# A change to a kernel

A Trainium2 kernel in raw Bass. Each change is traced through the code before it is run; then its result is given, and at the end why.

## The inputs

The reference program's inputs, by name, type and shape:

~~~text
x: float32 [2, 512, 128]
ctx_1024: float32 [2, 77, 128]
mask_BxS2_ik0: int32 [2, 77]
L0_xattn_Wq: float32 [128, 128]
L0_xattn_Wk: float32 [128, 128]
L0_xattn_Wv: float32 [128, 128]
L0_xattn_Wo: float32 [128, 128]
L0_ffn_ln1_w: float32 [128]
L0_ffn_ln1_b: float32 [128]
L0_ffn_q_w: float32 [128, 128]
L0_ffn_q_b: float32 [128]
L0_ffn_k_w: float32 [128, 128]
L0_ffn_k_b: float32 [128]
L0_ffn_v_w: float32 [128, 128]
L0_ffn_v_b: float32 [128]
L0_ffn_o_w: float32 [128, 128]
L0_ffn_o_b: float32 [128]
L0_ffn_ln2_w: float32 [128]
L0_ffn_ln2_b: float32 [128]
L0_ffn_router_w: float32 [128, 16]
L0_ffn_fc1_w: float32 [16, 128, 512]
L0_ffn_fc1_b: float32 [16, 512]
L0_ffn_fc2_w: float32 [16, 512, 128]
L0_ffn_fc2_b: float32 [16, 128]
L1_xattn_Wq: float32 [128, 512]
L1_xattn_Wk: float32 [128, 512]
L1_xattn_Wv: float32 [128, 512]
L1_xattn_Wo: float32 [512, 128]
L1_xattn_bo: float32 [128]
L1_ffn_Wqkv: float32 [384, 128]
L1_ffn_bqkv: float32 [384]
L1_ffn_Wo: float32 [128, 128]
L1_ffn_bo: float32 [128]
L1_ffn_g1: float32 [128]
L1_ffn_be1: float32 [128]
L1_ffn_g2: float32 [128]
L1_ffn_be2: float32 [128]
L1_ffn_Wg: float32 [8, 128]
L1_ffn_W1: float32 [8, 128, 512]
L1_ffn_b1: float32 [8, 512]
L1_ffn_W2: float32 [8, 512, 128]
L1_ffn_b2: float32 [8, 128]
L2_xattn_Wq: float32 [1024, 128]
L2_xattn_Wk: float32 [1024, 128]
L2_xattn_Wv: float32 [1024, 128]
L2_xattn_Wu: float32 [128, 1024]
L2_xattn_bu: float32 [128]
L2_xattn_qn_w: float32 [64]
L2_xattn_qn_b: float32 [64]
L2_xattn_kn_w: float32 [64]
L2_xattn_kn_b: float32 [64]
L2_ffn_norm1_w: float32 [128]
L2_ffn_norm2_w: float32 [128]
L2_ffn_wq: float32 [128, 128]
L2_ffn_wk: float32 [128, 128]
L2_ffn_wv: float32 [128, 128]
L2_ffn_wo: float32 [128, 128]
L2_ffn_router_w: float32 [128, 8]
L2_ffn_sh_gate: float32 [128, 256]
L2_ffn_sh_up: float32 [128, 256]
L2_ffn_sh_down: float32 [256, 128]
L2_ffn_e_gate: float32 [8, 128, 256]
L2_ffn_e_up: float32 [8, 128, 256]
L2_ffn_e_down: float32 [8, 256, 128]
L3_xattn_Wq: float32 [1024, 128]
L3_xattn_Wk: float32 [1024, 128]
L3_xattn_Wv: float32 [1024, 128]
L3_xattn_Wo: float32 [128, 1024]
L3_xattn_bo: float32 [128]
L3_ffn_gate_v: float32 [8, 128]
L3_ffn_gate_g: float32 [8]
L3_ffn_gate_b: float32 [8]
L3_ffn_w1_v: float32 [8, 512, 128]
L3_ffn_w1_g: float32 [8, 512]
L3_ffn_b1: float32 [8, 512]
L3_ffn_w2_v: float32 [8, 128, 512]
L3_ffn_w2_g: float32 [8, 128]
L3_ffn_b2: float32 [8, 128]
~~~

## The kernel

This version passes the check below. Parts that the changes do not touch are left out, as marked.

~~~python
from contextlib import ExitStack
import numpy as np
import concourse.bass as bass
from concourse import mybir
ALU = mybir.AluOpType
ACT = mybir.ActivationFunctionType
F32 = mybir.dt.float32
BF16 = mybir.dt.bfloat16
I32 = mybir.dt.int32
AX_X = mybir.AxisListType.X
P = 128
B = 2
S = 512
TB = S // P
NT = B * TB
KV = 77
# ... lines 17 to 19 left out
FMIN = float(np.finfo(np.float32).min)
MASKED = 3.3895313892515355e38
ONES_IN_PAIRS = 1.0 + 127 / 65536
HALF, CHUNKS = 8 * KV, 5
CHUNKED = CHUNKS * P
XATTN = [
    dict(G=1, H=16, dh=8, mask=True, qk_norm=False, bias=False),
    dict(G=4, H=8, dh=64, mask=False, qk_norm=False, bias=True),
    dict(G=8, H=16, dh=64, mask=False, qk_norm=True, bias=True),
    dict(G=8, H=16, dh=64, mask=False, qk_norm=False, bias=True),
]
MOE = [
    dict(E=16, C=4, act=ACT.Gelu, W=1028),
    dict(E=8, C=4, act=ACT.Relu, W=1028),
    dict(E=8, C=2, act=ACT.Silu, W=768),
    dict(E=8, C=4, act=ACT.Silu, W=1028),
]
# ... lines 37 to 42 stand in the diff
    p = np.arange(P)
    f = np.float32
    return {
        "ident": np.eye(P, dtype=f),
# ... lines 47 to 50 left out
        "firstness": np.broadcast_to(16.0 - np.arange(16, dtype=f), (P, 16)),
# ... lines 52 to 54 left out
        "places": np.broadcast_to(np.arange(1, P + 1, dtype=f), (P, P)),
        "queue": np.broadcast_to(np.arange(E0, dtype=f) * CAPACITY - 1, (P, E0)),
    }
def layout(inp):
    col = lambda v: v.reshape(-1, 1)
    row = lambda v: np.broadcast_to(v.reshape(1, -1), (P, v.size))
# ... lines 61 to 120 left out
    out.append(np.concatenate([inp[m + "w1_v"].transpose(0, 2, 1), down(inp[m + "w2_v"].transpose(0, 2, 1)), bias(inp[m + "b1"])], 2))
    return out
def cuts(at):
    return [at[n][0] + at[n][2] for n in ("x0_wo", "m0_b2", "m1_b2", "m2_router", "m3_b2")]
# ... lines 125 to 131 stand in the diff
            return ctx.enter_context(nc.sbuf_tensor(name, shape, dt))
        def sem(name):
            return ctx.enter_context(nc.semaphore(name))
        def sems(names):
            return [sem(n) for n in names.split()]
        ends = cuts(at)
        held = sb("held", [P, ends[-1]])
        def w(name, lo=0, hi=None):
            a, r, c = at[name]
            return held[0:r, a + lo:a + (c if hi is None else hi)]
        x_res = sb("x_res", [P, NT * P])
        r_res = sb("r_res", [P, NT * P])
        xT_all = sb("xT_all", [P, NT * P])
        keys_of_tokens = sb("keys_of_tokens", [P, B * 16 * KV])
        values_out_all = sb("values_out_all", [P, B * 2 * CHUNKED])
        wexp = sb("wexp", [P, 2, 1028])
        mask_i = sb("mask_i", [P, B, 4 * KV], I32)
        stats = sb("stats", [P, NT, 6])
        mv = sb("mv", [P, NT, 2])
        var = sb("var", [P, 4, 16])
        rstd = sb("rstd", [P, 4, 16])
        small = sb("small", [P, 4, 64])
# ... lines 154 to 160 stand in the diff
        act_pad = sb("act_pad", [P, 4])
        psum = ctx.enter_context(nc.psum_tensor("psum", [P, 8 * BANK], F32))
        def bank(n, lo, hi, rows=P):
            return psum[0:rows, n * BANK + lo:n * BANK + hi]
# ... lines 165 to 173 left out
        X = take(dict(qT=8192, E=4 * CHUNKED, PT=3 * CHUNKED, sq=2048, xn=NT * P))
# ... lines 175 to 187 left out
        U = take(dict(P=16 * S, q=8 * S, k=8 * S, v0=TB * HS * 32, top=32, mp=48, rest=16, xn=S, lg=NT * 16, gap=32,
# ... lines 189 to 204 left out
        M = take(dict(h=2 * 2048, s=2048, w2n=1024, s2=8 * P, diag=8 * P, gv=P, gwT=8, ga=P, gb=P, gc=P,
                      m12=256, pre=256, tot=16, mk=256, gT=NT * P, gates=NT * 16))
        logits, xn_moe = U["lg"], values_out_all[:, 1280:1280 + NT * P]
        gates = M["gates"].rearrange("p (t e) -> p t e", t=NT)
        gatesT = M["gT"][0:16, :]
        rows3 = arena[:, 0:8192].rearrange("p (e n) -> p e n", e=8)
# ... lines 211 to 217 stand in the diff
        in_held = [sem(f"in_held{n}") for n in range(5)]
        dve_step, pool_step = sems("dve_step pool_step")
        x_stat, x_rstd, x_xn, x_xTp, x_xT = sems("x_stat x_rstd x_xn x_xTp x_xT")
        kn_ps, kn_ok, kT_ps, k_ps, v_ps, k_own, v_own = sems("kn_ps kn_ok kT_ps k_ps v_ps k_own v_own")
        ksq_ok, kvar_ok, krstd_ok = sems("ksq_ok kvar_ok krstd_ok")
        q_nat, centred = sems("q_nat centred")
        qsq_ok, qvar_ok, qrstd_ok, qn_ok, qnT_ps, qT_ok = sems("qsq_ok qvar_ok qrstd_ok qn_ok qnT_ps qT_ok")
        a_ps, a_ok, w_ps, w_ok, vw_ps, vw_ok, pads_ok, bias_ok, ext_ok = sems(
            "a_ps a_ok w_ps w_ok vw_ps vw_ok pads_ok bias_ok ext_ok")
        sc_ps, e_sub, e_exp, e_inv, e_mul, pT_ps, pT_ok, y_ps, x_done = sems(
            "sc_ps e_sub e_exp e_inv e_mul pT_ps pT_ok y_ps x_done")
        a_stat, a_rstd, h0_ok, b_xn, s_xTp, s_xT, qkv_ps = sems(
            "a_stat a_rstd h0_ok b_xn s_xTp s_xT qkv_ps")
        ones_set, wide_set, pj_ps, hi_ok, v_in_ok = sems("ones_set wide_set pj_ps hi_ok v_in_ok")
        k_split, q_split, n_in = sems("k_split q_split n_in")
        part_out = [sem(f"part_out{n}") for n in range(B)]
        rep_in = [sem(f"rep_in{n}") for n in range(4)]
        top_in = [sem(f"top_in{n}") for n in range(2)]
        us_ps, us_ok, ut_ps, ut_ok, uo_ps, ov_ok, top_ok = sems("us_ps us_ok ut_ps ut_ok uo_ps ov_ok top_ok")
        t_ccT, t_ccS, t_y = sems("t_ccT t_ccS t_y")
        m_stat, m_rstd, m_xn, m_xTp, m_xT, lg_ps, lg_ok = sems("m_stat m_rstd m_xn m_xTp m_xT lg_ps lg_ok")
        g_sub, g_exp, g_m, g_loc, gate_ok, gT_ps, gT_ok, b2_ps, b2_ok = sems(
            "g_sub g_exp g_m g_loc gate_ok gT_ps gT_ok b2_ps b2_ok")
        w_in = [sem(f"w_in{n}") for n in range(2)]
        h_ps, h_ok, sg_ok, h2_ok, ye_ps, acc_ok, w2n_ok = sems("h_ps h_ok sg_ok h2_ok ye_ps acc_ok w2n_ok")
# ... lines 243 to 251 stand in the diff
        block = ctx.enter_context(nc.Block())
        def tile(i, j):
            return bass.ds(i * P + j * S, P)
        class Steps:
            def __init__(self, eng, semaphore):
                self.eng, self.sem, self.base, self.n, self.i, self.per = eng, semaphore, 0, 0, None, 0
# ... lines 258 to 262 left out
            def then(self, instruction):
                self.n += 1
                instruction.then_inc(self.sem, 1)
                at = self.base + self.n
                self.eng.wait_ge(self.sem, at if self.i is None else self.i * self.per + at)
# ... lines 268 to 306 left out
        def block_done(eng, n):
            if n == 0:
                eng.wait_ge(in_x, 16)
            elif n % 2:
                eng.wait_ge(x_done, 2 + NT * (n // 2 + 1))
            elif n == 2:
                eng.wait_ge(d_done, 1)
            elif n == 4:
                eng.wait_ge(f_done, 1)
            else:
                eng.wait_ge(acc_ok, 2 + KB[n // 2])
        def held_in(eng, n):
            eng.wait_ge(in_held[n], 16)
# ... lines 320 to 392 left out
        def group_loaded(eng, u, x):
            eng.wait_ge(rep_in[x % 4], 96 * (2 * u + x // 4 + 1))
        def top_loaded(eng, u, x):
            eng.wait_ge(top_in[x % 2], 64 * (4 * u + x // 2 + 1))
        def split_stored(eng, u, b):
            eng.wait_ge(part_out[b], 96 * (u + 1))
# ... lines 399 to 401 left out
        def run_queues(eng, *lagged):
            def steps(e, k, i):
                for do, ahead in lagged:
# ... lines 405 to 415 stand in the diff
            n = MOE[l]["E"] + (l == 2)
            def pair(e0, more):
                for side in range(2):
# ... lines 419 to 436 left out
            with eng.Fori(0, trips - 1) as i:
# ... lines 438 to 445 left out
        def _(sp):
            sp.dma_start(x_res[:, :].rearrange("p (t d) -> p t d", d=P),
                         x.rearrange("(t p) d -> p t d", p=P)).then_inc(in_x, 16)
            first = 0
            for n, end in enumerate(ends):
                sp.dma_start(held[:, first:end], packed[:, first:end]).then_inc(in_held[n], 16)
# ... lines 452 to 457 stand in the diff
                sp.dma_start(wexp[:, side:side + 1, 0:W], src).then_inc(w_in[side], 16)
# ... lines 459 to 464 stand in the diff
                sp.dma_start(dst, D["y"][:, side * P:(side + 1) * P].unsqueeze(1)).then_inc(d_stored[side], 16)
# ... lines 466 to 471 stand in the diff
                for n, (k_ready, k_at, q_ready, q_at) in enumerate(((hi_ok, first, hi_ok, first + 1),
                                                                    (k_split, first, q_split, first),
                                                                    (k_split, first + 1, q_split, first + 1))):
                    sp.wait_ge(k_ready, k_at)
                    sp.dma_start(parts_k[u, b, n].rearrange("(p n) t -> p n t", n=3),
                                 k_parts[:, n, :].unsqueeze(1).broadcast_to([P, 3, S])).then_inc(part_out[b], 16)
                    sp.wait_ge(q_ready, q_at)
                    sp.dma_start(q_rows[:, n, :], q_parts[:, n, :]).then_inc(part_out[b], 16)
            def load_group(u, x):
                b, g = divmod(x, 4)
                if x >= 4:
                    sp.wait_ge(ut_ps, t_count(u, "keys", 8 * (x - 4) + 7, 1))
                for n in range(3):
                    rows = slice(24 * n, 24 * n + 24)
                    sp.dma_start(k_ring[rows, x % 4, :, :],
                                 parts_k[u, b, n].rearrange("(h e) t -> e h t", e=24)[:, 4 * g:4 * g + 4, :])\
                      .then_inc(rep_in[x % 4], 16)
                    sp.dma_start(q_ring[rows, x % 4, :, :],
                                 parts_q[u, b].rearrange("(h e) t -> e h t", e=24)[:, 4 * g:4 * g + 4, :])\
                      .then_inc(rep_in[x % 4], 16)
            def load_top(u, x):
                sp.wait_ge(ut_ok, t_count(u, "top", x))
                for j in range(4):
                    sp.dma_start(q_ring[ROWS:ROWS + 3, x % 4, j, :], top_row[3 * j:3 * j + 3, x % 2, :]).then_inc(top_in[x % 2], 16)
            def selfattn(u):
                store_split(u, 0)
                sp.wait_ge(ones_set, u + 1)
                split_stored(sp, u, 0)
                for x in range(4):
                    load_group(u, x)
                for x in range(GROUPS):
                    load_top(u, x)
                    if x == 1:
                        store_split(u, 1)
                        split_stored(sp, u, 1)
                    if 1 <= x < 5:
                        load_group(u, x + 3)
                    if x == 1:
                        for side in range(2):
                            if u == 0:
                                load0(side, side)
                            else:
                                load(2, side, side)
            selfattn(0)
            sp.wait_ge(uo_ps, 4 * 2 * GROUPS)
            for side in range(2, 4):
# ... lines 518 to 527 stand in the diff
                n = MOE[l]["E"] + (l == 2)
                sp.wait_ge(ye_ps, 2 + KB[l])
                if l == 2:
                    selfattn(1)
# ... lines 532 to 534 left out
                with sp.Fori(0, (n - 2) // 2) as i:
                    for side in range(2):
                        sp.wait_ge(ye_ps, i * 4 + (2 + KB[l] + 2 * side + 2))
                        load(l, i * 2 + (side + 2), side)
                if n % 2:
                    sp.wait_ge(ye_ps, 2 + KB[l] + 2 * (n - 2))
                    load(l, n - 1, 0)
            block_done(sp, 8)
            sp.dma_start(out.rearrange("(t p) d -> p t d", p=P),
                         x_res[:, :].rearrange("p (t d) -> p t d", d=P)).then_inc(stored, 16)
            sp.wait_ge(stored, 16)
        @block.gpsimd
        def _(pool):
# ... lines 548 to 590 left out
            def xattn(l):
                L = XATTN[l]
                all_tokens(x_stat, l + 1, x_rstd)
                if L["bias"]:
                    pool.wait_ge(x_xn, B * (l + 1))
                    x3 = x_res[:, :].rearrange("p (t d) -> p t d", d=P)
                    pool.tensor_tensor(x3, x3, w(f"x{l}_bo").unsqueeze(1).broadcast_to([P, NT, P]), ALU.add).then_inc(bias_ok, 1)
# ... lines 598 to 604 left out
                for n in range(HALVES[l]):
# ... lines 606 to 616 left out
                    inv = small[:, n % 4, 16:24].unsqueeze(2).broadcast_to([P, 8, KV])
                    pool.tensor_tensor(e, e, inv, ALU.mult).then_inc(e_mul, 1)
            def selfattn(u):
# ... lines 620 to 637 left out
                        pool.memset(U["v1"], 1.0).then_inc(wide_set, 1)
                    if x == 1:
                        split_keys(u, 1)
                        split_queries(u, 1)
# ... lines 642 to 653 stand in the diff
                pool.wait_ge(n_max, 2)
                gv = small[0:8, 0, 33:34]
                step.then(pool.tensor_tensor(gv, gv, half[0:8, 0:1], ALU.pow))
                pool.tensor_tensor(gv, gv, w("m3_gate_g"), ALU.mult).then_inc(n_pow, 1)
# ... lines 658 to 662 left out
            def experts3():
                pool.wait_ge(n_s2, 2)
                with pool.Fori(0, 4) as i:
                    for side in range(2):
                        pool.wait_ge(w_in[side], i * 16 + 16 * (WB[3][side] + 1))
                        carry(5 + side)
                        pool.tensor_copy(s1_now[:, side, :], s1_all[:, bass.ds(i * 8 + side * 4, 4)])
                        pool.tensor_tensor(w2n[:, side, :].rearrange("p (c d) -> p c d", d=P),
                                           wexp[:, side, 512:1024].rearrange("p (c d) -> p c d", d=P),
                                           M["s2"][:, bass.ds(i * 256 + side * P, P)].unsqueeze(1).broadcast_to([P, 4, P]),
# ... lines 673 to 693 left out
        def _(act):
# ... lines 695 to 738 left out
            def xattn(l):
# ... lines 740 to 769 left out
                for n in range(HALVES[l] + TURN):
                    at = FIRST_HALF[l] + n
                    if n < HALVES[l]:
                        act.wait_ge(e_sub, at + 1)
                        e = E4[l][:, n % 4, 0:HALF]
                        act.activation(e, e, ACT.Exp, scale=1.0 if L["mask"] else dh ** -0.5).then_inc(e_exp, 1)
# ... lines 776 to 878 left out
            def gating(l):
                E_ = MOE[l]["E"]
                if l in (0, 2):
                    act.wait_ge(g_sub, [1, 0, 2][l])
                    act.activation(M["gc"][:, 0:NT * E_], M["gc"][:, 0:NT * E_], ACT.Exp).then_inc(g_exp, 1)
# ... lines 884 to 888 left out
                if l == 2:
                    act.wait_ge(g_sub, 3)
                    act.activation(M["gc"][:, 0:NT * E_], M["gc"][:, 0:NT * E_], ACT.Exp).then_inc(g_exp, 1)
                if l != 2:
                    turned_gates(l)
            def turned_gates(l):
                E_ = MOE[l]["E"]
                act.wait_ge(gT_ps, [1, 2, 0, 3][l])
                act.activation(gatesT[0:E_, :], psum[0:E_, GB[l] * BANK:(GB[l] + 2) * BANK], ACT.Copy).then_inc(gT_ok, 1)
            def experts(l):
# ... lines 899 to 935 left out
            def norms3():
                held_in(act, 4)
                block_done(act, 7)
                act.activation(M["gv"][0:8, :], w("m3_gate_v"), ACT.Square, accum_out=small[0:8, 0, 32:33]).then_inc(n_gv, 1)
                act.wait_ge(n_gvT, 1)
                act.activation(M["gwT"], bank(7, 0, 8), ACT.Copy).then_inc(n_gv, 1)
            def norm_rows3():
                for n in range(2):
                    act.wait_ge(n_row, n + 1)
                    act.activation(M["s2"][:, n * BANK:(n + 1) * BANK], bank(4 + n, 0, BANK), ACT.Copy).then_inc(n_s2, 1)
            def experts0():
                def activate(e, side, i):
                    act.wait_ge(d_H, e + 1)
                    act.wait_ge(w0_in[side], i * 16 + 16)
                    for c in range(4):
                        last = act.activation(D["h"][:, side % 2 * BANK + c * P:side % 2 * BANK + (c + 1) * P],
# ... lines 952 to 961 left out
            for l in range(4):
# ... lines 963 to 971 left out
                if l:
                    experts(l)
# ... lines 974 to 977 left out
        def _(dve):
            step = Steps(dve, dve_step)
            dve.sem_inc(h2_ok, 4)
            dve.sem_inc(acc_ok, 2)
            dve.sem_inc(d_xe, 2)
            dve.sem_inc(x_done, 2)
# ... lines 984 to 989 stand in the diff
                mask = mask_f.rearrange("p (b n) -> p b n", b=B).unsqueeze(2).broadcast_to([P, B, 2, 4 * KV])
                dve.tensor_scalar(ext, mask, 1.0, MASKED, ALU.subtract, ALU.mult).then_inc(ext_ok, 1)
            def carry(j):
                dve.memset(small[:, j, 63:64], 0.0)
            def moments(src, done, rms=False, eps=EPS_LN, tiles=range(NT)):
# ... lines 995 to 1001 left out
                mean, v, out_ = mv[:, lo:hi, 0:1], mv[:, lo:hi, 1:2], var[:, 0, lo:hi].unsqueeze(2)
# ... lines 1003 to 1007 left out
            def scaled(dst, src, rms=False, done=None, tiles=range(NT), to=0):
                for t in tiles:
                    a = slice(t * P, (t + 1) * P)
                    at = slice((t - to) * P, (t - to + 1) * P)
# ... lines 1012 to 1020 left out
            def wide(v, n=TB):
                return v.unsqueeze(1).broadcast_to([P, n, P])
# ... lines 1023 to 1042 left out
            def own_keys(l):
                keys = prepared(l)[0]
                if l == 0:
                    dve.wait_ge(k_ps, 1)
                    for b in range(B):
                        dve.tensor_tensor(heads_of(keys[:, b * 2 * HALF:(b + 1) * 2 * HALF]),
                                          bank(7, b * KV, (b + 1) * KV).unsqueeze(1).broadcast_to([P, HS, KV]),
                                          w("headmask").unsqueeze(2).broadcast_to([P, HS, KV]), ALU.mult).then_inc(k_own, 1)
# ... lines 1051 to 1086 left out
            def xattn(l):
# ... lines 1088 to 1136 left out
                for n in range(HALVES[l] + ADD):
# ... lines 1138 to 1147 left out
                    if n < HALVES[l]:
                        dve.wait_ge(sc_ps, at + 1)
                        step.then(dve.tensor_reduce(part(n, 0), scores_of(n), AX_X, ALU.max))
# ... lines 1151 to 1154 left out
                    if 1 <= n <= HALVES[l]:
                        dve.wait_ge(e_exp, at)
                        step.then(dve.tensor_reduce(part(n - 1, 1), weights_of(n - 1), AX_X, ALU.add))
# ... lines 1158 to 1168 left out
            def self_moments(u, b):
# ... lines 1170 to 1178 left out
                step.then(last)
                v = mv[:, lo:hi, 1:2]
                dve.tensor_scalar(var[:, 0, lo:hi].unsqueeze(2), v, EPS_LN, None, ALU.add)
# ... lines 1182 to 1187 stand in the diff
                for t in batch(b):
                    last = dve.tensor_scalar(xn_self[:, (t - b * TB) * P:(t - b * TB + 1) * P], x_res[:, t * P:(t + 1) * P],
                                             mv[:, t, 0:1], rstd[:, 1, t:t + 1], ALU.subtract, ALU.mult)
                last.then_inc(b_xn, 1)
            def self_values(u, b, n):
# ... lines 1193 to 1200 left out
                if u == 0:
                    v_b = w("s0_v_b").rearrange("p (h d) -> p h d", d=DS).unsqueeze(1).broadcast_to([P, TB, HS, DS])
# ... lines 1203 to 1205 left out
            def selfattn(u):
                l = 2 * u
                def maximum(a):
# ... lines 1209 to 1214 left out
                    dve.tensor_reduce(top[:, x % 2, qt, j:j + 2], src, AX_X, ALU.max, negate=True).then_inc(us_ok, 1)
                def normalise(x):
# ... lines 1217 to 1219 left out
                    inv = small[:, 2 + x % 2, 0:16].rearrange("p (t j) -> p t j", t=TB).unsqueeze(3)
                    dve.wait_ge(us_ps, s_count(u, "values", x))
                    step.then(dve.reciprocal(inv, src[:, :, :, DS:DS + 1]))
                    dve.tensor_tensor(c_self[:, b * TB:(b + 1) * TB, g, :, :], src[:, :, :, 0:DS],
                                      inv.broadcast_to([P, TB, 4, DS]), ALU.mult).then_inc(us_ok, 1)
# ... lines 1225 to 1236 left out
                def routed(b):
                    E_ = MOE[l]["E"]
# ... lines 1239 to 1266 left out
            def experts_input(l, src):
                dve.wait_ge(m_rstd, MOE_AT[l] + 1)
                if l == 1:
                    scaled(src, src)
                    step.then(dve.tensor_tensor(tiles(src[:, :]), tiles(src[:, :]), wide(w("h_g1"), NT), ALU.mult))
                    for b in range(B):
                        a = src[:, b * S:(b + 1) * S]
                        dve.tensor_tensor(tiles(a), tiles(a), wide(w("h_be1")), ALU.add).then_inc(m_xn, 1)
                else:
                    scaled(xn_moe, src, done=m_xn)
                E_ = MOE[l]["E"]
                dve.wait_ge(lg_ps, l // 2 + 1)
                src = bank(XT[l] + 2, 0, NT * E_)
                if l == 3:
                    dve.tensor_tensor(logits[:, 0:NT * E_].rearrange("p (t e) -> p t e", e=E_),
                                      src.rearrange("p (t e) -> p t e", e=E_),
                                      w("m3_gate_b").unsqueeze(1).broadcast_to([P, NT, E_]), ALU.add).then_inc(lg_ok, 1)
                else:
                    dve.tensor_copy(logits[:, 0:NT * E_], src).then_inc(lg_ok, 1)
# ... lines 1286 to 1290 left out
            def two_token():
# ... lines 1292 to 1312 left out
                dve.tensor_tensor(s4, s4, top.unsqueeze(2).broadcast_to([P, 2, 2, 16]), ALU.subtract).then_inc(t1_e, 1)
# ... lines 1314 to 1332 left out
            def norms3():
# ... lines 1334 to 1336 left out
                dve.tensor_scalar(M["gv"][0:8, :], w("m3_gate_v"), small[0:8, 0, 33:34], None, ALU.mult).then_inc(n_pow, 1)
# ... lines 1338 to 1341 left out
                        last = dve.tensor_scalar(M["diag"][:, e * P:(e + 1) * P], w("ident"), s2_col[:, e:e + 1], None, ALU.mult)
                    last.then_inc(n_diag, 1)
            def top_mask(dst, src, n, shape):
# ... lines 1345 to 1350 left out
                step.then(dve.tensor_reduce(first, dst, AX_X, ALU.max))
                step.then(dve.tensor_tensor(dst, dst, bc(first), ALU.is_equal))
            def gating(l):
                E_ = MOE[l]["E"]
                shape = [P, NT, E_]
                n = NT * E_
                bc = lambda v: v.unsqueeze(2).broadcast_to(shape)
                t3 = lambda v: v[:, 0:n].rearrange("p (t e) -> p t e", e=E_)
                LG, ga, gb, gc = t3(logits), t3(M["ga"]), t3(M["gb"]), t3(M["gc"])
                G_ = gates[:, :, 0:E_]
# ... lines 1361 to 1366 left out
                elif l == 3:
                    top_mask(ga, LG, 0, shape)
                    step.then(dve.scalar_tensor_tensor(M["gc"][:, 0:n], M["ga"][:, 0:n], FMIN, logits[:, 0:n], ALU.mult, ALU.add))
                    top_mask(gb, gc, 1, shape)
                    dve.tensor_tensor(G_, ga, gb, ALU.add).then_inc(gate_ok, 1)
                else:
                    m1, m2 = (M["m12"][:, k * n:k * n + n] for k in range(2))
                    top_mask(t3(m1), LG, 0, shape)
                    step.then(dve.scalar_tensor_tensor(M["gc"][:, 0:n], m1, FMIN, logits[:, 0:n], ALU.mult, ALU.add))
# ... lines 1376 to 1378 left out
                    step.then(dve.tensor_reduce(total, gc, AX_X, ALU.add))
                    step.then(dve.reciprocal(total, total))
                    step.then(dve.tensor_tensor(gc, gc, bc(total), ALU.mult))
                if l == 0:
                    m12 = M["m12"].rearrange("p (k t e) -> p k t e", k=2, t=NT)
                    pre = M["pre"].rearrange("p (k t e) -> p k t e", k=2, t=NT)
                    step.then(dve.memset(pre[:, :, 0, :], 0.0))
                    for t in range(1, NT):
                        step.then(dve.tensor_tensor(pre[:, :, t, :], pre[:, :, t - 1, :], m12[:, :, t - 1, :], ALU.add))
# ... lines 1388 to 1395 stand in the diff
                    dve.tensor_tensor(gc, gc, bc(small[:, 0, 0:NT]), ALU.subtract).then_inc(g_sub, 1)
                    dve.wait_ge(g_exp, 3)
                    step.then(dve.tensor_tensor(M["ga"][:, 0:n], m1, m2, ALU.add))
                    step.then(dve.tensor_tensor(ga, ga, gc, ALU.mult))
                    step.then(dve.tensor_reduce(total, ga, AX_X, ALU.add))
                    step.then(dve.reciprocal(total, total))
                    step.then(dve.tensor_tensor(G_, ga, bc(total), ALU.mult))
                    step.then(dve.memset(gates[:, :, E_:E_ + 1], 1.0))
                if l != 2:
                    add_biases(l)
            def add_biases(l):
                acc = r_res if l == 1 else x_res
# ... lines 1408 to 1411 left out
            def gates0():
                E_ = E0
                n = NT * E_
                shape = [P, NT, E_]
                bc = lambda v: v.unsqueeze(2).broadcast_to(shape)
                ga = M["ga"][:, 0:n].rearrange("p (t e) -> p t e", e=E_)
# ... lines 1418 to 1429 stand in the diff
                step.then(dve.tensor_scalar(total, total, float(np.finfo(np.float32).eps), None, ALU.max))
                step.then(dve.reciprocal(total, total))
                step.then(dve.tensor_scalar(total, total, 0.8, None, ALU.mult))
                dve.tensor_tensor(G_, ga, bc(total), ALU.mult).then_inc(gate_ok, 1)
                dve.wait_ge(gate_ok, 1)
                mk4 = M["mk"].rearrange("p (k t e) -> p k t e", k=2, t=NT)
                for k in range(2):
                    step.then(dve.tensor_tensor(mk4[:, k], mk4[:, k], G_, ALU.mult))
                step.then(dve.tensor_reduce(D["slot"][:, 48:64], q3(M["mk"]), AX_X, ALU.add))
            def experts(l):
                acc = r_res if l == 1 else x_res
                gflat = M["gates"]
# ... lines 1442 to 1451 left out
                def gather(e, side, b):
                    dve.wait_ge(ye_ps, e * 2 + (2 + KB[l] + b + 1))
                    dve.wait_ge(acc_ok, e * 2 + (2 + KB[l] + b - 1))
                    for t in range(TB):
                        a = acc[:, b * S + t * P:b * S + t * P + P]
                        last = dve.scalar_tensor_tensor(a, bank(4 + b, t * P, t * P + P),
                                                        gflat[:, bass.ds(e + (b * TB + t) * 16, 1)], a, ALU.mult, ALU.add)
# ... lines 1459 to 1466 left out
            def experts0():
                def features(e, side, i):
                    dve.wait_ge(d_T, e + 1)
                    dve.tensor_scalar(D["xe"][:, side % 2 * P:(side % 2 + 1) * P], bank(side % 2, 0, P),
                                      w("s0_ln2_w"), w("s0_ln2_b"), ALU.mult, ALU.add).then_inc(d_xe, 1)
                def answer(e, side, i):
                    dve.wait_ge(d_O, e + 1)
# ... lines 1474 to 1480 stand in the diff
                                      ranks.rearrange("p (t e) -> p t e", e=E0)[:, :, bass.ds(e, 1)].broadcast_to([P, NT, P]),
                                      ALU.is_equal).then_inc(d_hot, 1)
                run_queues(dve, (selected, 3), (features, 2), (answer, 0))
                gates0()
                own_values(1)
                raw = row_sums.rearrange("p (e c) -> p e c", c=8)
                for e in range(8):
                    dve.wait_ge(n_sq, e + 1)
                    last = dve.tensor_reduce(raw[:, e, :], rows3[:, e, :].rearrange("p (c n) -> p c n", n=P), AX_X, ALU.add)
                step.then(last)
                step.then(dve.tensor_reduce(s2_col, raw[:, :, 4:8], AX_X, ALU.add))
# ... lines 1492 to 1494 left out
                for n in range(2 * NT):
# ... lines 1496 to 1498 left out
                    last = dve.scalar_tensor_tensor(a, D["back"][:, n * P:(n + 1) * P], D["slot"][:, 48 + n:49 + n], a,
# ... lines 1500 to 1504 left out
            def last_norm():
                moments(r_res, f_stat)
                key_variances()
                dve.wait_ge(f_rstd, 1)
                scaled(r_res, r_res)
                step.then(dve.tensor_tensor(tiles(r_res[:, :]), tiles(r_res[:, :]), wide(w("h_g2"), NT), ALU.mult))
                step.then(dve.tensor_tensor(tiles(r_res[:, :]), tiles(r_res[:, :]), wide(w("h_be2"), NT), ALU.add))
                dve.tensor_tensor(x_res[:, :], x_res[:, :], r_res[:, :], ALU.add).then_inc(f_done, 1)
# ... lines 1513 to 1530 left out
        def _(pe):
            pe.sem_inc(ye_ps, 2)
            ident = w("ident")
            mm, turn = pe.matmul, pe.transpose
            def prep(l):
# ... lines 1536 to 1540 left out
                if l == 1:
                    pe.wait_ge(d_h, 2 + E0)
                    pe.wait_ge(d_y, 2 + E0)
# ... lines 1544 to 1563 left out
                def slot(entry):
                    n = entry - (2 if l == 2 else 3)
                    if n >= 0:
                        kind, i = kinds[n], n % len(parts)
                        first = FIRST_A[l] if kind == "a" else FIRST_W[l]
                        pe.wait_ge({"a": a_ok, "w": w_ok, "vw": vw_ok}[kind], first + i + 1)
# ... lines 1570 to 1603 left out
            def xattn(l):
# ... lines 1605 to 1651 left out
                rows = halves_of(keys_of_tokens[:, 0:len(prep_parts(l)) * HALF], l)
# ... lines 1653 to 1724 left out
            def selfattn(u):
# ... lines 1726 to 1805 left out
                def turn_tokens(b):
                    t_free("tokens", b)
                    pe.wait_ge(m_xn, 2 * l + b + 1)
                    turn_tiles(t_bank("tokens", b), xn_moe, b, ut_ps)
                def router(b):
                    E_ = MOE[l]["E"]
# ... lines 1812 to 1865 left out
            def experts_input(l, src):
                for b in range(B):
                    pe.wait_ge(m_xn, 2 * l + b + 1)
                    turn_tiles(XT[l] + b, src, b, m_xTp)
                E_ = MOE[l]["E"]
# ... lines 1871 to 1893 left out
            def norms3():
                held_in(pe, 4)
                pe.wait_ge(n_pow, 2)
                turn(bank(7, 0, 8), M["gv"][0:8, :], ident[0:8, 0:8]).then_inc(n_gvT, 1)
# ... lines 1898 to 1903 left out
            def gating(l):
                E_ = MOE[l]["E"]
# ... lines 1906 to 1913 left out
            def biases(l):
                E_ = MOE[l]["E"]
# ... lines 1916 to 1927 left out
            def experts(l):
# ... lines 1929 to 1959 left out
                else:
                    pe.wait_ge(m_xT, l + 1)
                    pe.wait_ge(lg_ok, l // 2 + 1)
# ... lines 1963 to 1968 stand in the diff
                        last = mm(bank(side % 2, 0, P), xn_moe[:, t * P:(t + 1) * P], chosen[side % 2][:, t * P:(t + 1) * P],
                                  start=(t == 0), stop=(t == NT - 1))
                    last.then_inc(d_T, 1)
                def hidden(e, side, i):
                    pe.wait_ge(w0_in[side], i * 16 + 16)
                    pe.wait_ge(d_xe, e + 3)
                    pe.wait_ge(d_h, e + 1)
                    for c in range(4):
                        last = mm(bank(2 + side % 2, c * P, (c + 1) * P), W0[side][:, c * P:(c + 1) * P],
                                  D["xe"][:, side % 2 * P:(side % 2 + 1) * P], start=True, stop=True)
                    last.then_inc(d_H, 1)
                def output(e, side, i):
                    pe.wait_ge(d_h, e + 3)
                    pe.wait_ge(d_y, e + 1)
                    for c in range(4):
                        last = mm(bank(4 + side % 2, 0, P), D["h"][:, side % 2 * BANK + c * P:side % 2 * BANK + (c + 1) * P],
                                  W0[side][:, BANK + c * P:BANK + (c + 1) * P], start=(c == 0), stop=(c == 3))
                    last.then_inc(d_O, 1)
                run_queues(pe, (queue, 2), (hidden, 1), (output, 0))
                prep(1)
                biases(0)
            for l in range(4):
# ... lines 1991 to 1999 left out
                if l:
                    experts(l)
# ... lines 2002 to 2004 left out
def kernel(**inputs):
# ... lines 2006 to 2009 left out
    at, first = {}, 0
    for name, block in blocks.items():
        at[name] = (first, block.shape[0], block.shape[1])
        first += block.shape[1]
    packed = np.zeros((P, first), np.float32)
    for name, block in blocks.items():
        a, rows, cols = at[name]
        packed[0:rows, a:a + cols] = block
    mask = np.ascontiguousarray(np.broadcast_to(np.tile(inp["mask_BxS2_ik0"], (1, 4)), (P, B, 4 * KV)))
    arrays = {"x": np.ascontiguousarray(inp["x"].reshape(B * S, P)), "mask": mask, "packed": packed}
    for l, e in enumerate(expert_layout(inp)):
        arrays[f"experts{l}"] = np.ascontiguousarray(e)
    arrays["rows"] = np.ascontiguousarray(row_layout(inp))
# ... lines 2023 to 2032 stand in the diff
~~~

## The check

Each version is built for the chip and then run in the instruction-level simulator with its race detector on. The run must end, and the outputs must be finite and agree with the reference within bounds. A version can fail by a data race, a semaphore race, a deadlock, NaN or inf, wrong values, a read of memory that it has not written, or a refusal by the build. The simulator fills memory that was never written with NaN and refuses most reads of bytes that still belong to an earlier tile.

## Change 1, to the kernel above

~~~diff
--- before.py
+++ after.py
@@ -37,6 +37,7 @@
 CAPACITY = 2 * -(-B * S // 16)
 E0 = 16
 SLOTS = E0 * CAPACITY
+DROPPED = 2 * SLOTS
 assert CAPACITY == P
 HS, DS = 16, 8
 def constants():
@@ -125,7 +126,7 @@
 def row_layout(inp):
     w1, w2 = inp["L3_ffn_w1_v"], inp["L3_ffn_w2_v"]
     return np.concatenate([w1.reshape(8, 4, P, P).transpose(0, 2, 1, 3).reshape(8, P, 4 * P), w2], 2)
-def program(nc, x, mask, packed, experts, rows, out, answers, parts_q, parts_k, at):
+def program(nc, x, mask, packed, experts, rows, out, queued, answers, parts_q, parts_k, at):
     ctx = ExitStack()
     with ctx:
         def sb(name, shape, dt=F32):
@@ -154,7 +155,7 @@
         arena = sb("arena", [P, ARENA])
         pool_pad = sb("pool_pad", [P, 8])
         n_sum = sb("n_sum", [P, 40])
-        slot_i = sb("slot_i", [P, 16], I32)
+        slot_i = sb("slot_i", [P, 32], I32)
         s1_now = sb("s1_now", [P, 2, 4])
         ident_bf = sb("ident_bf", [P, P], BF16)
         later_bf = sb("later_bf", [P, P], BF16)
@@ -211,7 +212,7 @@
         s1_all, s2_col = n_sum[:, 0:32], n_sum[:, 32:40]
         hT, sg, w2n = two(M["h"]), two(M["s"]), two(M["w2n"])
         D = take(dict(past_M=12032, w=2 * 1028, xin=4 * P, xe=2 * P, h=2 * 512, y=4 * P, back=16 * P, loc=256, slot=64))
-        ranks, row_sums = D["xin"][:, 0:P], D["xin"][:, 2 * P:2 * P + 64]
+        ranks, row_sums = M["diag"][:, 0:P], M["diag"][:, P:P + 64]
         chosen = [D["back"][:, n * 1024:(n + 1) * 1024] for n in range(2)]
         W0 = [wexp[:, 0, :], wexp[:, 1, :], D["w"][:, 0:1028], D["w"][:, 1028:2056]]
         in_x, in_mask, stored, const_ok = sems("in_x in_mask stored const_ok")
@@ -243,9 +244,10 @@
         n_sq, n_max, n_inv, n_pow, n_ok, n_gv, n_gvT, n_diag, n_row, n_s2 = sems(
             "n_sq n_max n_inv n_pow n_ok n_gv n_gvT n_diag n_row n_s2")
         w0_in = [sem(f"w0_in{n}") for n in range(4)]
+        d_in = [sem(f"d_in{n}") for n in range(4)]
         d_stored = [sem(f"d_stored{n}") for n in range(4)]
         d_back = [sem(f"d_back{n}") for n in range(4)]
-        slots_ok, d_hot = sems("slots_ok d_hot")
+        zeros_set, zeros_out, slots_ok, scattered, d_hot = sems("zeros_set zeros_out slots_ok scattered d_hot")
         d_T, d_xe, d_H, d_h, d_O, d_y, d_done = sems("d_T d_xe d_H d_h d_O d_y d_done")
         f_stat, f_rstd, f_done = sems("f_stat f_rstd f_done")
         t1_e, t1_p, t1_av = sems("t1_e t1_p t1_av")
@@ -405,11 +407,11 @@
                     if isinstance(e, int) and not 0 <= e + ahead < E0:
                         continue
                     do(e + ahead, (k + ahead) % 4, i + (k + ahead) // 4)
-            for e in range(-max(ahead for _, ahead in lagged), 0):
+            for e in range(-max(ahead for _, ahead in lagged), 4):
                 steps(e, e, 0)
-            with eng.Fori(0, E0 // 4 - 1) as i:
+            with eng.Fori(0, E0 // 4 - 2) as i:
                 for k in range(4):
-                    steps(i * 4 + k, k, i)
+                    steps(i * 4 + (4 + k), k, i + 1)
             for k in range(4):
                 steps(E0 - 4 + k, k, E0 // 4 - 1)
         def expert_order(eng, l, first, second, between):
@@ -452,6 +454,10 @@
                 first = end
                 if n == 0:
                     sp.dma_start(mask_i[:, :, :], mask).then_inc(in_mask, 16)
+            sp.wait_ge(zeros_set, 1)
+            for n in range(SLOTS // 1024):
+                sp.dma_start(queued[n * 1024:(n + 1) * 1024, :].rearrange("(p t) d -> p (t d)", p=P),
+                             r_res[:, :]).then_inc(zeros_out, 16)
             def load(l, e, side):
                 W = MOE[l]["W"]
                 src = experts[l].rearrange("e p n -> p e n")[:, bass.ds(e, 1), :]
@@ -459,6 +465,9 @@
             def load0(e, side):
                 src = experts[0].rearrange("e p n -> p e n")[:, bass.ds(e, 1), :]
                 sp.dma_start(W0[side].unsqueeze(1), src).then_inc(w0_in[side], 16)
+            def load_queue(e, side):
+                src = queued.rearrange("(e p) d -> p e d", p=P)[:, bass.ds(e, 1), :]
+                sp.dma_start(D["xin"][:, side * P:(side + 1) * P].unsqueeze(1), src).then_inc(d_in[side], 16)
             def store_answer(e, side):
                 sp.wait_ge(d_y, e + 3)
                 dst = answers.rearrange("(e p) d -> p e d", p=P)[:, bass.ds(e, 1), :]
@@ -466,6 +475,7 @@
             def load_ahead(e, side):
                 sp.wait_ge(d_O, e + 1)
                 load0(e + 4, side)
+                load_queue(e + 4, side)
             def store_split(u, b):
                 q_rows = parts_q[u, b].rearrange("(p n) t -> p n t", n=3)
                 first = 2 * (B * u + b) + 1
@@ -518,10 +528,18 @@
                 load0(side, side)
             for e in range(8):
                 sp.dma_start(rows3[:, e, :], rows[e]).then_inc(n_in, 16)
-            with sp.Fori(0, E0 // 4 - 1) as i:
+            for e in range(4):
+                if e == 2:
+                    sp.wait_ge(scattered, 16 * 16)
+                    for side in range(4):
+                        load_queue(4 + side, side)
+                sp.wait_ge(d_O, e + 1)
+                load0(e + 4, e)
+                store_answer(e, e)
+            with sp.Fori(0, E0 // 4 - 2) as i:
                 for k in range(4):
-                    load_ahead(i * 4 + k, k)
-                    store_answer(i * 4 + k, k)
+                    load_ahead(i * 4 + (4 + k), k)
+                    store_answer(i * 4 + (4 + k), k)
             for k in range(4):
                 store_answer(E0 - 4 + k, k)
             for l in range(1, 4):
@@ -642,12 +660,20 @@
                 batch_tokens(1, m_stat, MOE_AT[l] + 2, m_rstd)
             def queues():
                 pool.wait_ge(slots_ok, 1)
+                pool.wait_ge(zeros_out, 16 * (SLOTS // 1024))
+                pool.wait_ge(m_xn, B)
+                for k in range(2):
+                    for t in range(NT):
+                        pool.indirect_dma_start(
+                            queued, bass.IndirectOffsetOnAxis(ap=slot_i[:, k * NT + t:k * NT + t + 1], axis=0),
+                            xn_moe[:, t * P:(t + 1) * P], None, bounds_check=SLOTS - 1, oob_is_err=False)\
+                            .then_inc(scattered, 16)
                 for side in range(4):
                     pool.wait_ge(d_stored[side], 16 * (1 + E0 // 4))
                 for n in range(2 * NT):
                     pool.indirect_dma_start(
                         D["back"][:, n * P:(n + 1) * P], None, answers,
-                        bass.IndirectOffsetOnAxis(ap=slot_i[:, n:n + 1], axis=0))\
+                        bass.IndirectOffsetOnAxis(ap=slot_i[:, 2 * NT + n:2 * NT + n + 1], axis=0))\
                         .then_inc(d_back[n // 4], 16)
             def router_norm3():
                 held_in(pool, 4)
@@ -984,6 +1010,7 @@
             dve.sem_inc(d_y, 2)
             for side in range(4):
                 dve.sem_inc(d_stored[side], 16)
+            dve.memset(r_res[:, :], 0.0).then_inc(zeros_set, 1)
             def mask_term():
                 dve.wait_ge(in_mask, 16)
                 step.then(dve.tensor_copy(mask_f, mask_i[:, :, :].rearrange("p b n -> p (b n)")))
@@ -1182,6 +1209,8 @@
                 dve.tensor_scalar(var[:, 1, lo:hi].unsqueeze(2), v, 1.0 + eps2, EPS_LN * eps2, ALU.mult, ALU.add)\
                    .then_inc(a_stat, 1)
             def self_residual(u, b):
+                if u == 0 and b == 0:
+                    dve.wait_ge(zeros_out, 16 * (SLOTS // 1024))
                 scaled(r_res, x_res, tiles=batch(b))
             def self_normal(u, b):
                 dve.wait_ge(a_rstd, SELF_AT[2 * u] + b + 1)
@@ -1388,8 +1417,19 @@
                     dve.tensor_tensor(M["tot"], pre[:, 0, NT - 1, :], m12[:, 0, NT - 1, :], ALU.add).then_inc(g_m, 1)
                     dve.wait_ge(g_loc, 1)
                     step.then(dve.scalar_tensor_tensor(M["mk"], bank(0, 0, 2 * n), float(CAPACITY), M["m12"], ALU.is_le, ALU.mult))
-                    step.then(dve.tensor_tensor(D["loc"], bank(0, 0, 2 * n), M["mk"], ALU.mult))
-                    step.then(dve.tensor_tensor(ranks, D["loc"][:, 0:n], D["loc"][:, n:2 * n], ALU.add))
+                    q3 = lambda v: v.rearrange("p (n e) -> p n e", e=E_)
+                    place, kept, to = (D["slot"][:, a:a + 16] for a in (0, 16, 32))
+                    step.then(dve.tensor_tensor(q3(D["loc"]), q3(bank(0, 0, 2 * n)),
+                                                w("queue").unsqueeze(1).broadcast_to([P, 2 * NT, E_]), ALU.add))
+                    step.then(dve.tensor_tensor(D["loc"], D["loc"], M["mk"], ALU.mult))
+                    step.then(dve.tensor_reduce(place, q3(D["loc"]), AX_X, ALU.add))
+                    step.then(dve.tensor_reduce(kept, q3(M["mk"]), AX_X, ALU.add))
+                    step.then(dve.tensor_scalar(to, kept, -float(DROPPED), float(DROPPED), ALU.mult, ALU.add))
+                    step.then(dve.tensor_tensor(to, to, place, ALU.add))
+                    dve.tensor_copy(slot_i[:, 16:32], place)
+                    dve.tensor_copy(slot_i[:, 0:16], to).then_inc(slots_ok, 1)
+                    step.then(dve.tensor_tensor(M["pre"], bank(0, 0, 2 * n), M["mk"], ALU.mult))
+                    step.then(dve.tensor_tensor(ranks, M["pre"][:, 0:n], M["pre"][:, n:2 * n], ALU.add))
                     return
                 if l == 2:
                     step.then(dve.tensor_reduce(small[:, 0, 0:NT], gc, AX_X, ALU.max))
@@ -1418,12 +1458,6 @@
                 G_ = gates[:, :, 0:E_]
                 total = small[:, 0, 24:32]
                 q3 = lambda v: v.rearrange("p (n e) -> p n e", e=E_)
-                place = D["slot"][:, 0:16]
-                step.then(dve.tensor_tensor(q3(M["pre"]), q3(M["mk"]),
-                                            w("queue").unsqueeze(1).broadcast_to([P, 2 * NT, E_]), ALU.mult))
-                step.then(dve.tensor_tensor(M["pre"], M["pre"], D["loc"], ALU.add))
-                step.then(dve.tensor_reduce(place, q3(M["pre"]), AX_X, ALU.add))
-                dve.tensor_copy(slot_i[:, 0:16], place).then_inc(slots_ok, 1)
                 step.then(dve.tensor_tensor(M["ga"], M["mk"][:, 0:n], M["mk"][:, n:2 * n], ALU.add))
                 step.then(dve.tensor_tensor(M["ga"], M["ga"], M["gc"], ALU.mult))
                 step.then(dve.tensor_reduce(total, ga, AX_X, ALU.add))
@@ -1474,7 +1508,9 @@
                     dve.wait_ge(d_stored[side], i * 16 + 16)
                     dve.tensor_copy(D["y"][:, side * P:(side + 1) * P], bank(4 + side % 2, 0, P)).then_inc(d_y, 1)
                 def selected(e, side, i):
-                    if not isinstance(e, int) or e > 1:
+                    if not isinstance(e, int) or e > 3:
+                        return
+                    if e > 1:
                         dve.wait_ge(d_T, e - 1)
                     dve.tensor_tensor(chosen[side % 2].rearrange("p (t c) -> p t c", c=P),
                                       w("places").unsqueeze(1).broadcast_to([P, NT, P]),
@@ -1963,6 +1999,11 @@
                 expert_order(pe, l, hidden, output, lambda late: gating(l) if late else None)
             def experts0():
                 def queue(e, side, i):
+                    if not isinstance(e, int) or e > 3:
+                        pe.wait_ge(d_in[side], i * 16)
+                        pe.wait_ge(d_xe, e + 1)
+                        turn(bank(side % 2, 0, P), D["xin"][:, side * P:(side + 1) * P], ident).then_inc(d_T, 1)
+                        return
                     pe.wait_ge(d_hot, e + 1)
                     pe.wait_ge(d_xe, e + 1)
                     for t in range(NT):
@@ -2023,10 +2064,10 @@
     nc = bacc.Bacc("TRN2", target_bir_lowering=False, num_devices=1)
     ap = {n: nc.dram_tensor(n, a.shape, mybir.dt.from_np(a.dtype), kind="ExternalInput").ap() for n, a in arrays.items()}
     out = nc.dram_tensor("out", (B * S, P), F32, kind="ExternalOutput").ap()
-    answers = nc.dram_tensor("answers", (SLOTS, P), F32, kind="Internal").ap()
+    queued, answers = (nc.dram_tensor(n, (SLOTS, P), F32, kind="Internal").ap() for n in ("queued", "answers"))
     parts_q = nc.dram_tensor("parts_q", (2, B, 3 * P, S), BF16, kind="Internal").ap()
     parts_k = nc.dram_tensor("parts_k", (2, B, 3, 3 * P, S), BF16, kind="Internal").ap()
-    program(nc, ap["x"], ap["mask"], ap["packed"], [ap[f"experts{l}"] for l in range(4)], ap["rows"], out, answers,
+    program(nc, ap["x"], ap["mask"], ap["packed"], [ap[f"experts{l}"] for l in range(4)], ap["rows"], out, queued, answers,
             parts_q, parts_k, at)
     r = run_bass_kernel_spmd(nc, [arrays], core_ids=[0])
     return r.results[0]["out"].reshape(B, S, P)
~~~

### Trace

1. The diff, in order.
- `DROPPED = 2 * SLOTS` = 4096, with SLOTS = 16·128 = 2048. `program` gains the DRAM tensor `queued`, [2048,128].
- `slot_i` grows from 16 to 32 columns. `ranks` and `row_sums` move from `D["xin"]` to `M["diag"]`.
- New semaphores: `d_in[0..3]`, `zeros_set`, `zeros_out`, `scattered`.
- `run_queues` peels trips 0 to 3; the `Fori` has two trips.
- SP writes zeros to `queued` from `r_res`, gains `load_queue`, and peels its expert loop.
- Pool scatters `xn_moe` into `queued` and gathers with `slot_i` columns 16 to 31.
- DVE zeroes `r_res`, waits `zeros_out` in `self_residual`, computes slots in `gating(0)`, and limits `selected` to e ≤ 3.
- PE `queue` transposes `D["xin"]` for e ≥ 4.

2. Loop indices. `steps(e, e, 0)` for e up to 3 gives index e+ahead, side (e+ahead)%4 and i = (e+ahead)//4. For e=2, ahead=2 that is expert 4, side 0, i=1. `Fori(0, 2)` covers e = 4..11 with `i + 1`, so i again equals expert//4; the tail covers 12..15. With ahead=2 PE visits 0..5 in the peel, 6..13 in the loop and 14, 15 in the tail: each expert once. In the loop e is symbolic, so `selected` returns and `queue` takes the transpose branch; both agree with experts ≥ 6.

3. `d_in` counts. SP loads experts 4..7, then `load_queue(e + 4, side)` for e = 4..11, which is 8..15. Side 0 gets 4, 8, 12: values 16, 32, 48. PE waits `i * 16`: 16 for 4, 32 for 8, 48 for 12. Only one load per side is in flight: the load of e+4 follows `d_O >= e+1`, and output(e) depends on the turn of e. The same wait protects the `xin` slot against overwrite before PE has read it.

4. Can the peel deadlock? SP blocks at e=2 on `scattered >= 256`, after needing `d_O >= 2` and `d_y >= 4`. PE trip 0 is queue(2), hidden(1), output(0); trip 1 is queue(3), hidden(2), output(1). These use `chosen`, not `d_in`. DVE has selected(3) in trip 0 (`d_T >= 2`) and features(3) in trip 1 (`d_T >= 4`, from queue(3)). So `d_O` reaches 2 without SP's wait. PE trip 2 starts with queue(4), which needs `d_in[0] >= 16`, issued by SP before its `d_O >= 3`. In the loop, queue(8) comes at trip 6 while its load needs `d_O >= 5` from trip 4. There is no cycle among these three.

5. Pool's part. `queues` formerly waited `slots_ok` from `gates0`, after all experts; now the scatter must finish in mid-stream. `slots_ok` comes from `gating(0)`, `zeros_out` from the start, `m_xn >= 2` from DVE's l=0 normalisation. If something called before `queues` on Pool waited for the end of the experts, this would hang. The call order is in lines left out; the printed waits give no such cycle. `queues` stands alone and its first waits are met early.

6. Scatter contents. `bank(0)` holds 1-based places; adding `queue` = e·128 − 1 and masking gives e·128 + place − 1, from 0 to 2047. `kept` is 1 or 0, so `to` is the place or 4096; the latter exceeds `SLOTS - 1` and is skipped by `oob_is_err=False`. Column k·8+t matches the (k t e) order of `mk`, and the data is tile t of `xn_moe`. Kept slots are distinct, so no row is written twice. For a dropped choice the gather reads row 0, and `mk` times the gate makes its weight 0.

7. Unfilled rows: two DMAs, 1024 rows each, [128, 1024] from `r_res`, give all 2048 rows zeros; `zeros_out` reaches 32 and Pool waits 32 before writing over them. The Trainium skill's DMA page says only the full completion count means the data landed; this wait takes the full count of both, and `scattered` takes all 16·16. Transposed zeros pass through the ln2 affine just as the old empty selection columns did.

8. `r_res`: memset, `zeros_set`, SP read, then the `zeros_out` wait before `scaled(r_res, ...)`. The printed earliest overwrite is that one; other writers (`acc` at l=1) come later. Earlier use in left-out lines is not visible.

9. Does `M["diag"]` collide? M's fields: h to 4096, s 6144, w2n 7168, s2 8192, diag 8192..9216. `rows3` ends at 8192, so its eight loads miss `ranks` (8192..8320) and `row_sums` (8320..8384). `U["q"]` also covers 8192..12288, but `m12`, `pre` and `mk` lie in the same range and are already written in this gating. Diagonal matrices are written by DVE after `s2_col` has been reduced. X's `E` starts at 8192 too; the printed DVE `xattn` writers follow `experts0` in program order.

10. `xin` is at 12032 + 2056 = 14088, inside U's k. SP already passed `uo_ps` at 4·2·GROUPS before loading `W0[2..3]`, and `ranks` no longer lives there. That suspicion ends here.

11. `M["pre"]` is rewritten after `g_loc`, so PE's use of it for locations has finished. `bank(0)` is read a third time; PE's next bank 0 write waits `d_hot`, which DVE signals later. The unsignalled copy to `slot_i[:, 16:32]` precedes the signalled one; the skill's PSUM page calls the VectorE queue strict FIFO, and the code elsewhere signals only the last of a run of writes.

12. Does the scatter's read of `xn_moe` finish before `values_out_all` is refilled? `prep(1)` waits `d_h` and `d_y` at 18, which follow turn(4), which follows `d_in`, which follows `scattered`. Pool's later work follows `d_stored` at 80. `chosen` is only overwritten by the gathers after that same wait.

13. Legality: the first `loc` operation has one PSUM input and an SBUF `queue`; the transpose is fp32 throughout, 128×128, into a 512-wide bank. `queue` is read earlier than before; it is a constant block of `held`, and its wait is among the left-out lines. Listed semaphores total about 154, below the 256 on the core, of which some are reserved. `slot_i` adds 64 bytes per partition.

14. Weighing: no printed fault survives. The riskiest new access is the queue load after the scatter, closed by `sp.wait_ge(scattered, 16 * 16)` with `zeros_out` ahead of the scatter. The remaining risk is Pool's unseen call order, which could hang. The forecast is a pass.

Verdict before the run: it passes the check (chance of passing: 80 in 100).

### Result

The version passed the check. It also gave the right result on a Trainium2 chip.

## Why change 1 passed

A near version deadlocked:

~~~text
DeadlockException: Deadlock detected!
simulate(): machine quiescent with 6 timeline(s) still parked — deadlock:
  Core 0: SP waits for PE, PE waits for SP.
  The program has branches, so an instruction said to be still to come may never run.
  Core 0: SP is stuck at I-203 (DMACopy, kernel.py:467): d_O (Sem245) is 2 and must be >= 3. PE I-7079 (Matmult, kernel.py:2025) would add 1, but comes 11 instructions after I-7065, where PE is stuck; 9 more instructions would add to it.
[cut]
~~~

From that version to this one:

~~~diff
--- before.py
+++ after.py
@@ -530,5 +530,5 @@
                 sp.dma_start(rows3[:, e, :], rows[e]).then_inc(n_in, 16)
             for e in range(4):
-                if e == 3:
+                if e == 2:
                     sp.wait_ge(scattered, 16 * 16)
                     for side in range(4):
~~~

The easiest break is a cycle between SP and PE in the peeled trips. In trip 2 PE runs `queue(4)` first, then `hidden(3)` and `output(2)`. `queue(4)` waits `pe.wait_ge(d_in[side], i * 16)`, that is `d_in[0] >= 16`; only `output(2)` raises `d_O` to 3. SP must therefore issue `load_queue(4, 0)` before it waits for 3.

`if e == 2:` stands above `sp.wait_ge(d_O, e + 1)`, so SP has only asked for `d_O >= 2` when it waits for `scattered` and loads the four queues. The value 2 comes from experts 0 and 1, which use `chosen` and need no queue load.

The near version had `e == 3`. SP then met `d_O >= 3` at e = 2 with no queue loaded. The message fits: SP is stuck at I-203 with `d_O` 2, needing 3. PE is stuck at I-7065, ahead of I-7079, which would add the 1. I-7065 is likely the turn of `queue(4)`; the message does not print its wait. The deciding rule, that each engine issues its waits in program order, follows from the code and the message.

The trace in hindsight. The forecast was right. Step 4 decided it: it places the queue loads "before its `d_O >= 3`" and finds trip 2 starting with `queue(4)`, exactly the order that the near version lost. 

Step 14 names the scatter-to-load order as the riskiest access; the near run shows that the place of the loads against `d_O` mattered as much, and step 4 had closed that. Steps 5, 8, 9 and 13 rested partly on left-out lines: Pool's call order, earlier `r_res` use, X's writers, the wait for the `queue` constants. The pass settles these for the simulator; on the chip only the right result in that run is known.

To carry over. When a loop is peeled and run ahead on one engine, find the first trip in which the consumer needs a new load, and check that the producer issues it before waiting on anything the consumer signals later in that trip.
